# A change to a kernel

A Trainium2 kernel in Tile. Each change is traced through the code before it is run; then its result is given, and at the end why.

## The inputs

From the reference program:

~~~python
kernel_name = 'mk_seq_preln_d2_jaxref_r4_9938b0'
~~~

The reference program's inputs, by name, type and shape:

~~~text
L0_attn_x: float32 [4, 1024, 256]
L0_attn_W_qkv: float32 [256, 768]
L0_attn_W_out: float32 [256, 256]
L0_ffn_gate_w: float32 [256, 8]
L0_ffn_gate_b: float32 [8]
L0_ffn_rw1: float32 [8, 256, 512]
L0_ffn_rb1: float32 [8, 512]
L0_ffn_rw2: float32 [8, 256, 512]
L0_ffn_rb2: float32 [8, 512]
L0_ffn_rw3: float32 [8, 512, 256]
L0_ffn_rb3: float32 [8, 256]
L0_ffn_sw1: float32 [2, 256, 512]
L0_ffn_sb1: float32 [2, 512]
L0_ffn_sw2: float32 [2, 256, 512]
L0_ffn_sb2: float32 [2, 512]
L0_ffn_sw3: float32 [2, 512, 256]
L0_ffn_sb3: float32 [2, 256]
L1_attn_wq: float32 [256, 256]
L1_attn_bq: float32 [256]
L1_attn_wk: float32 [256, 256]
L1_attn_bk: float32 [256]
L1_attn_wv: float32 [256, 256]
L1_attn_bv: float32 [256]
L1_attn_wo: float32 [256, 256]
L1_attn_bo: float32 [256]
L1_attn_gamma: float32 [256]
L1_attn_beta: float32 [256]
L1_ffn_gate_w: float32 [256, 8]
L1_ffn_experts: float32 [8, 256, 256]
~~~

## The kernel

This version passes the check below. Parts that the changes do not touch are left out, as marked.

~~~python
from contextlib import ExitStack
import concourse.bass as bass
import concourse.tile as tile
from concourse import mybir
from concourse._compat import with_exitstack
from concourse.masks import make_identity
F32 = mybir.dt.float32
F32R = mybir.dt.float32r
BF16 = mybir.dt.bfloat16
I32 = mybir.dt.int32
U32 = mybir.dt.uint32
AF = mybir.ActivationFunctionType
ALU = mybir.AluOpType
AX = mybir.AxisListType
PSUM = bass.MemoryType.PSUM
P = 128
D = 256
NB = 4
S = 1024
NT = NB * S // P
UT = 4
UN = UT * P
NU = NT // UT
H = 16
DH = 16
WIN = 64
E = 8
FF = 512
NF = FF // P
CAP = S // E
# ... lines 31 to 67 left out
):
# ... lines 69 to 80 left out
    def mm_on(*args, **kw):
        return on_tensor(nc.tensor.matmul, *args, **kw)
    def turn_on(*args, **kw):
        return on_tensor(nc.tensor.transpose, *args, **kw)
    lines = {"scalar": [], "vector": [], "gpsimd": []}
    def in_line(engine: str, do, *args, **kw):
        with ExitStack() as behind:
            for ins in lines[engine]:
                behind.enter_context(tc.issue_after(ins))
            done = do(*args, **kw)
        lines[engine][:] = [done.ins]
        return done
    const = ctx.enter_context(tc.tile_pool(name="const", bufs=1))
    small = ctx.enter_context(tc.tile_pool(name="small", bufs=3))
    work = ctx.enter_context(tc.tile_pool(name="work", bufs=3))
    banks = ctx.enter_context(ExitStack())
    sets = {}
    def open_banks(**sizes):
        banks.close()
        sets.clear()
        for name, n in sizes.items():
            sets[name] = banks.enter_context(
                tc.tile_pool(name=f"ps_{name}", bufs=n, space=PSUM)
# ... lines 104 to 106 left out
    def two_banks():
        return sets["two"].tile([P, 1024], F32, tag="two", name="two")
# ... lines 109 to 120 left out
    open_banks(one=7, acc=1)
    def one_bank():
        if "one" in sets:
            return lone_bank("one")
        turns.append(0)
        return acc_bank() if len(turns) % 2 else misc_bank()
    turns = []
    x_rows = x_in.rearrange("b s d -> (b s) d")
    out_rows = out.rearrange("b s d -> (b s) d")
    x_t = []
# ... lines 131 to 134 left out
    ident = const.tile([P, P], F32, tag="ident", name="ident")
# ... lines 136 to 145 left out
        base=-DH,
        pattern=[[-32, 4], [0, 32]],
        channel_multiplier=1,
    )
    minus_row = const.tile([P, 1], F32, tag="minus_row", name="minus_row")
    nc.vector.tensor_reduce(minus_row, dsel, AX.X, ALU.max, negate=True)
    wide = const.tile([P, NU, 2, UN], F32, tag="wide", name="wide")
# ... lines 153 to 158 left out
    first_w.append(first_pool.tile([P, NF, D], F32, name="first2"))
# ... lines 160 to 195 left out
        for kc in range(2):
# ... lines 197 to 202 left out
        for kc in range(2):
# ... lines 204 to 212 left out
        across = small.tile([P, P], F32, tag="across", name="across")
        rows = slice(0, 32 * len(tokens))
# ... lines 215 to 217 left out
        rows = slice(0, 32 * n)
# ... lines 219 to 221 left out
        across = gates_across(
            one_bank(), gw,
            [lambda kc, j=j: wide[:, u, kc, j * P : (j + 1) * P] for j in range(UT)],
        )
# ... lines 226 to 282 left out
    with ExitStack() as lc:
        wpool = lc.enter_context(tc.tile_pool(name="a0_w", bufs=1))
# ... lines 285 to 292 left out
        with tc.tile_pool(name="a0_raw", bufs=1) as rpool:
# ... lines 294 to 320 left out
        behind = wpool.tile([P, 1, WIN], I32, name="behind")
# ... lines 322 to 332 left out
        first_row = wpool.tile([P, 1], F32, name="first_row")
# ... lines 334 to 340 left out
        for n, row in enumerate((minus_row, first_row)):
# ... lines 342 to 381 left out
            def turned(j: int):
                xn = xns.pop(u * UT + j)
                tp = misc_bank()
                for kc in range(2):
                    turn_on(tp[:, kc * P : (kc + 1) * P], xn[:, kc * P : (kc + 1) * P], ident)
                nc.scalar.copy(
                    xnT[:, :, j * P : (j + 1) * P],
                    tp[:, : 2 * P].rearrange("p (k t) -> p k t", k=2),
                )
# ... lines 391 to 508 left out
        def weigh(i: int):
# ... lines 510 to 536 left out
            for ab in range(2):
                heads = pt[:, 2 * ab : 2 * ab + 2].rearrange("p r g o c -> p (r g) o c")
                for h in range(2):
                    rows = slice(WIN * h, WIN * h + WIN)
                    for o in range(2):
                        part = heads[rows, :, o]
                        if o == h:
                            nc.gpsimd.affine_select(
                                out=part, in_=part, compare_op=ALU.is_ge, fill=0.0,
                                base=0, pattern=[[0, 8], [1, WIN]], channel_multiplier=-1,
# ... lines 547 to 549 left out
                        else:
                            nc.gpsimd.affine_select(
                                out=part, in_=part, compare_op=ALU.is_ge, fill=0.0,
                                base=-1, pattern=[[0, 8], [-1, WIN]], channel_multiplier=1,
                            )
            return pt
        def sums(i: int, pt, oT_ps):
            v, w = vals.pop(i), mixed.pop(i)
            for g in range(4):
                for o in range(2):
                    for r in range(4):
                        c = g * P + o * WIN
                        mm_on(
# ... lines 563 to 567 left out
                            skip_group_check=True,
# ... lines 569 to 606 left out
                turned_tile(i, xk[i] if i < UT else work.tile([P, D], F32, tag="xn", name="xn"))
# ... lines 608 to 614 left out
                turned_tile(i, work.tile([P, D], F32, tag="xn", name="xn"))
# ... lines 616 to 627 left out
                turned_tile(i, work.tile([P, D], F32, tag="xn", name="xn"))
# ... lines 629 to 645 left out
        for _ in project(0):
# ... lines 647 to 661 left out
        for i in range(NT + LAG + 2):
# ... lines 663 to 682 left out
            if middle:
                next(middle[0])
                late.append(middle.pop())
# ... lines 686 to 693 left out
            if 0 <= last < NT:
                sums(last, pts.pop(last), oT_ps)
                oTs[last] = work.tile([P, 512], F32, tag="oT", name="oT0", bufs=2)
                nc.scalar.copy(oTs[last], oT_ps)
        for _ in early_job:
            pass
        in_turn.clear()
        open_pairs()
    def paced(ins, other):
        tc.add_manual_dep(
            ins,
            other.name,
            mybir.DependencyInfo(mybir.DependencyClass.Sync, mybir.DependencyReason.DATA),
            reason="pace",
        )
    fc = ctx.enter_context(ExitStack())
    fpool = fc.enter_context(tc.tile_pool(name="f1_w", bufs=1))
    fdram = fc.enter_context(tc.tile_pool(name="f1_d", bufs=1, space=bass.MemoryType.DRAM))
    TB = S // P
    SEQS = (range(NB - 1), range(NB - 1, NB))
    gw1 = fpool.tile([P, 2, 32], F32, name="gw1")
    nc.vector.memset(gw1, 0.0)
    nc.sync.dma_start(out=gw1[:, :, :E], in_=gate1_w.rearrange("(k p) e -> p k e", p=P))
    expert_no_i = fpool.tile([P, E], I32, name="expert_no_i")
    nc.gpsimd.iota(expert_no_i, pattern=[[1, E]], base=0, channel_multiplier=0)
# ... lines 719 to 725 stand in the diff
    for b in range(NB):
        nc.gpsimd.dma_start(
            out=y_d[b][:E, :].rearrange("o (p n) -> (o p) n", p=4), in_=none
        )
    ones1 = fpool.tile([P, P], F32, name="ones1")
    nc.gpsimd.memset(ones1, 1.0)
    ffn0 = ExitStack()
    with ExitStack() as lc:
        wpool = ffn0.enter_context(tc.tile_pool(name="f0_w", bufs=1))
        spool = ffn0.enter_context(tc.tile_pool(name="f0_s", bufs=1))
        pool = ffn0.enter_context(tc.tile_pool(name="f0", bufs=2))
        f0pool = pool
        SPARE = 4
        kept = ExitStack()
        kpool = kept.enter_context(tc.tile_pool(name="f0_k", bufs=1))
        dram = fc.enter_context(tc.tile_pool(name="f0_d", bufs=1, space=bass.MemoryType.DRAM))
# ... lines 742 to 745 left out
        order = []
        for n in range(PAIRS):
            order.append((2 * n, 2, n))
            if (n + 1) * (NBLK - PAIRS) // PAIRS > n * (NBLK - PAIRS) // PAIRS:
                n = PAIRS + n * (NBLK - PAIRS) // PAIRS
                order.append((PAIRS + n, 1, n))
# ... lines 752 to 762 left out
        down_i = wpool.tile([P, E], I32, name="down_i")
        nc.gpsimd.iota(down_i, pattern=[[-1, E]], base=E, channel_multiplier=0)
# ... lines 765 to 768 left out
        nc.gpsimd.affine_select(
            out=before_m, in_=before_m, compare_op=ALU.is_ge, fill=0.0,
            base=-1, pattern=[[1, P]], channel_multiplier=-1,
# ... lines 772 to 775 left out
        nc.gpsimd.iota(full_i, pattern=[[P, NT]], base=0, channel_multiplier=0)
# ... lines 777 to 791 left out
        def choose():
            def t2(name):
                return small.tile([P, NT, 1], F32, tag=f"{name}_g", name=name)
            def wide(a):
# ... lines 796 to 852 left out
        for _ in range(2):
            for done in shared(E, first_w, next(first_units)):
                keep(done, 1)
        ps = one_bank()
        pos_ps = ps[:, : (NT + 1) * E].rearrange("p (i e) -> p i e", e=E)
        mm(
            pos_ps[:, :NT, :], lhsT=before_m, rhs=marks, start=True, stop=False,
            skip_group_check=True,
        )
        for i in range(NT):
            mm(
# ... lines 864 to 868 left out
                skip_group_check=True,
# ... lines 870 to 873 left out
        over = wpool.tile([P, E, NT], F32, tag="by_expert", name="over")
# ... lines 875 to 907 left out
        behind = wpool.tile([P, NT, E], F32, tag="by_expert", name="behind")
# ... lines 909 to 914 left out
        slots = []
# ... lines 916 to 959 left out
        for job in todo:
            for done in shared(*job):
# ... lines 962 to 964 left out
                for i, k in rows_left[:many]:
                    sc = nc.gpsimd.indirect_dma_start(
                        out=xs_d[:, :],
                        out_offset=bass.IndirectOffsetOnAxis(ap=slots[k][:, i : i + 1], axis=0),
                        in_=xn_all[i][:, :],
                        in_offset=None,
# ... lines 971 to 997 left out
        def turned_block(xb, nt: int):
            cols = nt * P
# ... lines 1000 to 1012 left out
        def up(xbT, ws, nt: int, n: int):
            cols = nt * P
            glu = pool.tile([P, NF, BT], F32, tag="glu", name="glu_b")
            fs = 512 // cols
            for f0 in range(0, NF, fs):
# ... lines 1018 to 1029 left out
                for ff in range(fs):
                    f = f0 + ff
                    act = pool.tile([P, BT], F32, tag="act", name="act_b", bufs=3)
                    nc.scalar.activation(
# ... lines 1034 to 1036 left out
                        bias=b_blk[0][:, f, n : n + 1],
# ... lines 1038 to 1071 left out
        ahead = fetch_block(*order[0])
        xbT = turned_block(ahead[2], order[0][1])
        last = None
        for m, (t0, nt, n) in enumerate(order):
            ws, b3_t, _ = ahead
            if m + 1 < len(order):
                ahead = fetch_block(*order[m + 1])
            glu = up(xbT, ws, nt, n)
            if m + 1 < len(order):
                xbT = turned_block(ahead[2], order[m + 1][1])
# ... lines 1082 to 1084 left out
            if m < NT:
                paced(
                    nc.gpsimd.tensor_tensor(x_t[m], x_t[m], sb3_b, ALU.add).ins, newest_glu[0]
# ... lines 1088 to 1090 left out
    def wait(n: int):
        for _ in range(n):
            yield 0
    def gate_steps(i0: int, i1: int, bank, lag: int):
        if lag:
            yield from wait(lag)
            roots_aside(i0, i1)
        else:
            roots(i0, i1)
        yield from wait(lag)
        xns = []
        for t in range(i0, i1):
            xn = gpool.tile([P, D], F32, tag="xng", name="xng", bufs=4)
            last_xn[:] = [
                (nc.gpsimd if lag else nc.vector)
                .tensor_scalar(
                    xn, x_t[t], mv_all[:, t, 0:1], rstd_all[:, t : t + 1], ALU.subtract, ALU.mult
# ... lines 1108 to 1114 stand in the diff
        xTs = []
        for j in range(0, i1 - i0, 2):
            pair = xns[j : j + 2]
            ps = bank()
            for h, xn in enumerate(pair):
                for kc in range(2):
                    c = (2 * h + kc) * P
                    turn_on(ps[:, c : c + P], xn[:, kc * P : (kc + 1) * P], ident)
            xT = gpool.tile([P, 4, P], F32, tag="xTg", name="xTg")
            n = 2 * len(pair)
            nc.scalar.copy(xT[:, :n, :].rearrange("p k t -> p (k t)"), ps[:, : n * P])
            xTs += [xT[:, 2 * h : 2 * h + 2, :] for h in range(len(pair))]
            yield 1
        yield from wait(lag)
        across = gates_across(bank(), gw1, [lambda kc, xT=xT: xT[:, kc, :] for xT in xTs])
        yield 1
        yield from wait(lag)
        nc.vector.tensor_scalar(
            gates[:, i0:i1, :],
            gates_down(bank(), across, i1 - i0),
# ... lines 1135 to 1139 left out
    def share_steps(g: int, bank, lag: int):
        n = len(SEQS[g])
        mine = gates[:, SEQS[g][0] * TB : (SEQS[g][-1] + 1) * TB, :]
        by_seq = mine.rearrange("p (b t) e -> p b t e", b=n)
        for _ in range(8):
            part = gpool.tile([P, n, E], F32, tag=f"part{g}", name="part")
            nc.vector.tensor_reduce(part, by_seq.rearrange("p b t e -> p b e t"), AX.X, ALU.add)
            for _ in range(lag):
                yield 0
            ps = bank()
            mm_on(
                ps[:, : n * E], lhsT=ones1, rhs=part.rearrange("p b e -> p (b e)"),
                start=True, stop=True,
            )
            rc = gpool.tile([P, n, 1, E], F32, tag=f"rc{g}", name="rc")
            nc.vector.reciprocal(
                rc[:, :, 0, :], ps[:, : n * E].rearrange("p (b e) -> p b e", b=n)
            )
            nc.vector.tensor_tensor(by_seq, by_seq, rc.to_broadcast([P, n, TB, E]), ALU.mult)
            rsum = gpool.tile([P, n * TB, 1], F32, tag=f"rsum{g}", name="rsum")
            nc.vector.tensor_reduce(rsum[:, :, 0], mine, AX.X, ALU.add)
            nc.vector.reciprocal(rsum, rsum)
            nc.vector.tensor_tensor(
                mine, mine, rsum.to_broadcast([P, n * TB, E]), ALU.mult
# ... lines 1164 to 1170 stand in the diff
        for n in range(32 // E):
            b = seqs[n % len(seqs)]
            nc.vector.tensor_copy(
                by_tile[:, :, n * E : (n + 1) * E], gates[:, b * TB : (b + 1) * TB, :]
            )
        yield 0
        cur = pool.tile([P, 4, S], F32, tag="cur", name="cur", bufs=1)
        for hf in range(2):
            ps = bank()
            for t in range(TB // 2):
                turn_on(
                    ps[:32, t * P : (t + 1) * P], by_tile[:, hf * TB // 2 + t], ident
                )
            nc.vector.tensor_copy(cur[:32, 0, hf * 512 : (hf + 1) * 512], ps[:32, :])
# ... lines 1185 to 1188 left out
        rounds = CAP // 8
        def of_round(k: int):
            return slice(32 * (k // 4), 32 * (k // 4) + 32), k % 4
        def behind(do, *args, **kw):
            return in_line("vector", do, *args, **kw)
        held = []
        for k in range(rounds):
            q, a = of_round(k)
            if held and k % 4 == 1:
                held.pop()()
                yield 1
            behind(nc.vector.max, out=top_v[q, a, :], in_=cur[q, a, :])
            yield 0
            if k + 1 < rounds:
                q1, a1 = of_round(k + 1)
                behind(
                    nc.vector.match_replace,
                    out=cur[q1, a1, :], in_to_replace=top_v[q, a, :], in_values=cur[q, a, :],
# ... lines 1207 to 1216 stand in the diff
                    out=top_i[rows, a, :], in_max=top_v[rows, a, :], in_values=cur[rows, a, :],
                )
# ... lines 1219 to 1240 stand in the diff
            def keep(ps=ps, n=n, part=part, kept=(slot_gate, slot_tok, slot_row)):
                slot_gate, slot_tok, slot_row = kept
                behind(nc.vector.tensor_copy, slot_tok, ps[:, n : 2 * n])
# ... lines 1244 to 1361 stand in the diff
        apool = lc.enter_context(tc.tile_pool(name="a1_e", bufs=2, side="right"))
        dram = lc.enter_context(tc.tile_pool(name="a1_d", bufs=2, space=bass.MemoryType.DRAM))
        HN = S // H
        HU = UN // HN
        NP = NT
        RING = 4
        TOGETHER = (3, 7, 11, 15, 19, 23, 27, 29, 30, 31)
        wv_t = wpool.tile([P, 2, D], F32, name="wv_t")
        nc.sync.dma_start(out=wv_t, in_=wv.rearrange("(k p) e -> p k e", p=P))
        wqk_t = []
        for n, w in enumerate((wq, wk)):
# ... lines 1373 to 1382 left out
        for n, b in enumerate((bq, bk)):
# ... lines 1384 to 1387 left out
        ps = one_bank()
        nc.tensor.transpose(ps[:, :4], b_raw, ident[:4, :4])
# ... lines 1390 to 1398 left out
        HR = 4 * DH
# ... lines 1400 to 1415 left out
        newest = {}
        def project(u: int):
            xnT = normed[u] = apool.tile([P, 2, UN], F32, tag="xnT", name="xnT_a1", bufs=1)
            for jp in range(UT // 2):
                xns = []
                for i in (u * UT + 2 * jp, u * UT + 2 * jp + 1):
                    xn = work.tile([P, D], F32, tag="xn", name="xn")
# ... lines 1423 to 1439 left out
            for n, w_t in enumerate(wqk_t):
# ... lines 1441 to 1451 left out
                for g in range(2):
                    bias = b_col[:, 2 * n + g : 2 * n + g + 1]
# ... lines 1454 to 1493 left out
        def load(p: int):
            u, i = divmod(p, UT)
            q_st, k_st = q_ring[p % RING].bitcast(F32), k_ring[p % RING].bitcast(F32)
            for hh in range(2):
# ... lines 1498 to 1500 left out
                for m in range(2):
                    row = HR * hh + 2 * DH * m
# ... lines 1503 to 1507 left out
        def maxima(p: int, j: int, kk: int, tops):
            q_st, k_st = q_ring[p % RING], k_ring[p % RING]
            if "one" in sets and kk:
                whole, sc = [], bank_pair()
            else:
                two = two_banks().rearrange("p (h c) -> p h c", h=2)
                whole, sc = [two], [two[:, 0], two[:, 1]]
            for hh in range(2):
                rows = slice(HR * hh, HR * hh + HR)
# ... lines 1517 to 1531 left out
        def max_rows(p: int, tops):
            top = small.tile([P, 2 * 8], F32, tag="top", name="top")
# ... lines 1534 to 1553 left out
        def scores(p: int, k: int, rp: int):
            q_st, k_st = q_ring[p % RING], k_ring[p % RING]
            sc = bank_pair()
            cols = slice(rp * 512, (rp + 1) * 512)
            for top in range(2):
                for hh in range(2):
                    rows = slice(HR * hh, HR * hh + HR)
# ... lines 1561 to 1573 left out
        def sums(p: int, k: int, hh: int, pts, oT_ps):
            n = 2 * p + hh
            for r in range(4):
                newest["tensor"] = mm_on(
# ... lines 1578 to 1582 left out
                    skip_group_check=True,
# ... lines 1584 to 1625 left out
        def finish(i0: int, ys):
            n = len(ys)
            lag = 2 if i0 + n < NT else 0
# ... lines 1629 to 1634 left out
            yield from wait(lag)
            rstd = small.tile([P, 4], F32, tag="rstd1", name="rstd1")
            if lag:
                inverse_roots(rstd[:, :n], mv[:, :n, 1])
            else:
                std = small.tile([P, 4], F32, tag="std1", name="std1")
                nc.scalar.activation(std[:, :n], mv[:, :n, 1], AF.Sqrt, bias=eps_t)
                nc.vector.reciprocal(rstd[:, :n], std[:, :n])
            yield from wait(lag)
            for j in range(n):
                x = x_t[i0 + j]
                v = nc.gpsimd if lag else nc.vector
                v.tensor_scalar(
                    ys[j], ys[j], mv[:, j, 0:1], rstd[:, j : j + 1], ALU.subtract, ALU.mult
# ... lines 1649 to 1651 left out
                v.tensor_tensor(x, x, ys[j], ALU.add)
                yield from wait(lag)
            yield from wait(2 * lag)
            for j in range(n):
                note(i0 + j)
                yield 0
            yield from wait(lag)
            gating.append(gate_steps(i0, i0 + n, misc_bank, 2 if lag else 0))
# ... lines 1660 to 1666 stand in the diff
            yield 0
        AHEAD = 12
        KT = 8
        outs, projects, between, gating, sort, aside = [], [], [], [], [], []
        def step(jobs) -> int:
            while jobs:
                did = next(jobs[0], None)
                if did is not None:
                    return did
                jobs.pop(0)
            return 0
        def some(idle: bool):
            with ExitStack() as behind:
                for ins in newest.values():
                    behind.enter_context(tc.issue_after(ins))
# ... lines 1682 to 1685 left out
        def all_of(jobs):
            while jobs:
                step(jobs)
        top_parts, noted = {}, []
        def maxima_step(m: int, kk: int):
            p, j = divmod(m, KT)
# ... lines 1692 to 1696 left out
            if j == KT - 1 and kk == 1:
                if "one" in sets:
                    noted.append(p)
                else:
                    max_rows(p, top_parts.pop(p))
        pools = {"yr": f0pool}
        landing, whole = [], []
        def fetch(i: int, k: int, behind=None):
            yr = pools["yr"].tile(
                [P, D], F32, tag="yr0", name="yr0", bufs=7 if pools["yr"] is f0pool else 4
            )
            ga = nc.gpsimd.indirect_dma_start(
                out=yr[:, :],
                out_offset=None,
                in_=ys_d[:, :],
                in_offset=bass.IndirectOffsetOnAxis(ap=slots[k][:, i : i + 1], axis=0),
# ... lines 1713 to 1716 left out
        def take(lag: int):
            while len(landing) > lag:
                i, k, yr = landing.pop(0)
# ... lines 1720 to 1773 left out
        for _ in beside:
            pass
        ffn0.close()
        gpool = fc.enter_context(tc.tile_pool(name="f1", bufs=2))
# ... lines 1778 to 1788 left out
        for _ in values(0):
# ... lines 1790 to 1795 left out
        before, oT_ps = None, None
        open_banks(one=5, two=1, acc=1)
        in_turn.append("all")
        for s in range(NP * KT + 1):
# ... lines 1800 to 1815 left out
            for half in range(2 if p < NP else 0):
                pts.append(scores(p, k, half))
                maxima_step(s + AHEAD, half)
            for half in range(2 if s else 0):
                sums(*divmod(s - 1, KT), half, before, oT_ps)
            for n in due:
                max_rows(n, top_parts.pop(n))
            for half in range(2):
                some(half == 0 or s + AHEAD >= NP * KT)
            before = pts
            if k == 0 and s:
                oT = work.tile([P, 4, 2, HN], F32, tag="oT", name="oT1", bufs=2)
                nc.scalar.copy(
# ... lines 1829 to 1834 left out
        with tc.issue_after(newest["scalar"]):
            first_root = small.tile([P, NT], F32, tag="std", name="std")
            nc.scalar.activation(first_root[:, :1], eps_t, AF.Sqrt)
        all_of(outs)
        while between or gating or sort or aside:
            for jobs in (between, gating, sort, aside):
                step(jobs)
    with ExitStack() as lc:
        wpool = lc.enter_context(tc.tile_pool(name="f2_w", bufs=1))
        pool = lc.enter_context(tc.tile_pool(name="f2", bufs=2))
        w_all = wide[:, :4].rearrange("p u k t -> p (u k t)").rearrange(
# ... lines 1846 to 2024 stand in the diff
    "L0_ffn_rw1", "L0_ffn_rb1", "L0_ffn_rw2", "L0_ffn_rb2", "L0_ffn_rw3", "L0_ffn_rb3",
    "L0_ffn_sw1", "L0_ffn_sb1", "L0_ffn_sw2", "L0_ffn_sb2", "L0_ffn_sw3", "L0_ffn_sb3",
    "L1_attn_wq", "L1_attn_bq", "L1_attn_wk", "L1_attn_bk", "L1_attn_wv", "L1_attn_bv",
    "L1_attn_wo", "L1_attn_bo", "L1_attn_gamma", "L1_attn_beta",
    "L1_ffn_gate_w", "L1_ffn_experts",
]
_OUTS = [((NB, S, D), "float32")]
def kernel(**inputs):
# ... lines 2033 to 2039 left out
    for name in _INS:
        a = _np.ascontiguousarray(inputs[name])
        arrays[f"in_{name}_dram"] = a
        args.append(nc.dram_tensor(f"in_{name}_dram", a.shape, _mybir.dt.from_np(a.dtype), kind="ExternalInput").ap())
    for i, (shape, dtype) in enumerate(_OUTS):
        dt = _mybir.dt.from_np(_np.dtype(dtype))
        args.append(nc.dram_tensor(f"out_{i}_dram", shape, dt, kind="ExternalOutput").ap())
# ... lines 2047 to 2049 left out
    got = tuple(r.results[0][f"out_{i}_dram"] for i in range(len(_OUTS)))
    return got[0]
~~~

## The check

Each version is built for the chip and then run in the instruction-level simulator with its race detector on. The run must end, and the outputs must be finite and agree with the reference within bounds. A version can fail by a data race, a semaphore race, a deadlock, NaN or inf, wrong values, a read of memory that it has not written, or a refusal by the build. The simulator fills memory that was never written with NaN and refuses most reads of bytes that still belong to an earlier tile. Tile gives a tile its slot at its first write; tiles of one tag take their slots in the order in which the code first writes them, while other ready work may be reordered; a deadlock over slots is found when the kernel is built. The race detector takes semaphore waits and drains, with what follows from them, as order. Queue order serves between TensorE's matmuls and transposes, except in the row-tile case below; on another engine it does not order a compute instruction's write after an earlier compute instruction's read, whatever the distance. It also counts as data races, when nothing orders them, two engines on one PSUM bank and 32-partition quadrant, reads included; two matmuls from different row tiles of one tiling mode into one bank and quadrant; and two Pool instructions in which different Q7 cores both read or both write the same 16 partitions, the cores being counted from each operand's start partition. A wait on an engine's compute instruction covers its earlier compute instructions. Most reads of SBUF or PSUM bytes last written under another tensor's name are refused, padding included.

## Change 1, to the kernel above

~~~diff
--- before.py
+++ after.py
@@ -719,7 +719,7 @@
     expert_no = fpool.tile([P, 1, E], F32, name="expert_no")
     nc.vector.tensor_copy(expert_no[:, 0, :], expert_no_i)
     gates = fpool.tile([P, NT, E], F32, name="gates")
-    xn_d = [fdram.tile([S, D], F32, name=f"xn_d{b}") for b in range(NB)]
+    xn_d = [fdram.tile([S, 2 * D], F32, name=f"xn_d{b}") for b in range(NB)]
     y_d = [fdram.tile([(1 + CAP) * E, D], F32, name=f"y_d{b}") for b in range(NB)]
     none = fpool.tile([4 * E, D // 4], F32, name="none")
     nc.gpsimd.memset(none, 0.0)
@@ -1108,7 +1108,10 @@
                 )
                 .ins
             ]
-            nc.gpsimd.dma_start(out=xn_d[t // TB][(t % TB) * P : (t % TB + 1) * P, :], in_=xn)
+            rows = xn_d[t // TB][(t % TB) * P : (t % TB + 1) * P, :]
+            (nc.gpsimd if lag else nc.sync).dma_start(out=rows[:, :D], in_=xn)
+            nc.sync.dma_start(out=rows[:, D:], in_=x_t[t])
+            nc.sync.dma_start(out=out_rows[t * P : (t + 1) * P, :], in_=x_t[t])
             xns.append(xn)
             yield 0
         yield from wait(2 * lag)
@@ -1164,7 +1167,7 @@
             )
             yield 1
     last_xn = []
-    def choose_parts(g: int, bank, after, parts: int):
+    def choose_parts(g: int, bank, groups):
         pool, seqs = gpool, SEQS[g]
         nr = len(seqs) * E
         by_tile = pool.tile([P, TB, 32], F32, tag="by_tile", name="by_tile", bufs=1)
@@ -1207,10 +1210,10 @@
                     imm_value=-1.0,
                 )
                 yield 0
-            if (k + 1) % (rounds // parts):
+            part = next((n for n, js in enumerate(groups) if k == 4 * js[-1] + 3), None)
+            if part is None:
                 continue
-            part = (k + 1) * parts // rounds - 1
-            rows = slice(part * P // parts, (part + 1) * P // parts)
+            rows = slice(32 * groups[part][0], 32 * groups[part][-1] + 32)
             for a in range(4):
                 behind(
                     nc.vector.max_index,
@@ -1219,22 +1222,18 @@
                 yield 0
             behind(nc.vector.tensor_copy, top_f[rows], top_i[rows])
             ps = bank()
-            n = nr // parts
+            each = nr // 4
+            n = each * len(groups[part])
             for k0, top in enumerate((top_v, top_f)):
-                for j in range(part * 4 // parts, (part + 1) * 4 // parts):
-                    q = slice(32 * j, 32 * j + 32)
-                    for h in range(parts):
-                        row = 64 * h + 32 * (j % 2) if parts == 2 else 32 * j
-                        with ExitStack() as order:
-                            if part:
-                                order.enter_context(tc.issue_after(newest["ranks"]))
-                            mm_on(
-                                ps[row : row + 32, k0 * n : (k0 + 1) * n],
-                                lhsT=top[q].rearrange("p a i -> p (a i)"),
-                                rhs=ident[q, 32 * j + h : 32 * j + nr : parts],
-                                start=True,
-                                stop=True,
-                            )
+                for m, j in enumerate(groups[part]):
+                    for r in range(4):
+                        mm_on(
+                            ps[32 * r : 32 * r + 32, k0 * n + m * each : k0 * n + (m + 1) * each],
+                            lhsT=top[rows].rearrange("p a i -> p (a i)"),
+                            rhs=ident[rows, 32 * j + r : 32 * j + nr : 4],
+                            start=True,
+                            stop=True,
+                        )
             slot_gate = pool.tile([P, n], F32, name=f"slot_gate{g}{part}", bufs=1)
             slot_tok = pool.tile([P, n], F32, name=f"slot_tok{g}{part}", bufs=1)
             slot_row = pool.tile([P, n], I32, name=f"slot_row{g}{part}", bufs=1)
@@ -1244,118 +1243,57 @@
                 behind(nc.vector.tensor_copy, slot_row, slot_tok)
                 nc.scalar.copy(slot_gate, ps[:, :n])
                 chosen[g, part] = kept
-                after()
             if k + 1 < rounds:
                 held.append(keep)
             else:
                 keep()
             yield 1
-    def take_rows(slots, columns, pool, behind=None):
-        xgs = []
-        for b, n in columns:
-            xg = pool.tile([P, D], F32, tag="xg", name="xg", bufs=24)
-            got = in_line(
-                "gpsimd", nc.gpsimd.indirect_dma_start,
-                out=xg[:, :],
-                out_offset=None,
-                in_=xn_d[b][:, :],
-                in_offset=bass.IndirectOffsetOnAxis(ap=slots[2][:, n : n + 1], axis=0),
-            )
-            if behind is not None:
-                paced(got.ins, behind)
-            xgs.append(xg)
-        return xgs
-    def turned(xgs, pool):
+    def scaled(xgs, slots, c: int, pool):
         ps = one_bank()
         for h, xg in enumerate(xgs):
+            by_gate = pool.tile([P, P], F32, tag="by_gate", name="by_gate", bufs=4)
+            in_line(
+                "scalar", nc.scalar.activation,
+                by_gate, ident, AF.Copy, scale=slots[0][:, c + h : c + h + 1],
+            )
             for kc in range(2):
-                c = (2 * h + kc) * P
-                turn_on(ps[:, c : c + P], xg[:, kc * P : (kc + 1) * P], ident)
+                mm_on(
+                    ps[:, (2 * h + kc) * P : (2 * h + kc + 1) * P],
+                    lhsT=xg[:, kc * P : (kc + 1) * P],
+                    rhs=by_gate,
+                    start=True,
+                    stop=True,
+                )
         xgT = pool.tile([P, 4, P], F32, tag="xgT", name="xgT", bufs=3)
         in_line("scalar", nc.scalar.copy, xgT.rearrange("p k t -> p (k t)"), ps)
         return xgT
-    def slots_of(b: int, e: int, first: int, n: int):
-        return y_d[b].rearrange("(r e) d -> e r d", e=E)[e, 1 + first : 1 + first + n, :]
-    def experts_on(g: int, columns, pool, w_all):
-        slot_gate = chosen[g, 0][0]
-        depth = 10
-        xgs = take_rows(chosen[g, 0], columns[:depth], pool)
-        def turn(m: int):
-            xgT = turned(xgs[m : m + 2], pool)
-            more = columns[m + depth : m + depth + 2]
-            if more:
-                xgs.extend(take_rows(chosen[g, 0], more, pool, lines["scalar"][0]))
-            return xgT
-        ahead = turn(0)
-        yield 0
-        for m in range(0, len(columns), 2):
-            xgT = ahead
-            if m + 2 < len(columns):
-                ahead = turn(m + 2)
-                yield m
-            ps = two_banks()
-            for h in range(2):
-                for kc in range(2):
+    def new_rows(xgs, xgT, pool, w_all):
+        ps = two_banks()
+        for h, xg in enumerate(xgs):
+            mm_on(
+                ps[:, h * D : (h + 1) * D], lhsT=ident, rhs=xg[:, D:],
+                start=(h == 0), stop=False, skip_group_check=True,
+            )
+        for h in range(2):
+            here = slice(h * D, (h + 1) * D)
+            for kc in range(2):
+                for r in range(4):
+                    strip = slice(32 * r, 32 * r + 32)
                     mm_on(
-                        ps[:, h * D : (h + 1) * D],
-                        lhsT=xgT[:, 2 * h + kc, :],
-                        rhs=w_all[:, (m + h) % E, kc, :],
-                        start=(kc == 0),
+                        ps[strip, here],
+                        lhsT=xgT[:, 2 * h + kc, strip],
+                        rhs=w_all[:, r + 4 * h, kc, :],
+                        start=False,
                         stop=(kc == 1),
+                        skip_group_check=True,
                     )
-            for h in range(2):
-                b, e = divmod(m + h, E)
-                yg = pool.tile([P, D], F32, tag="yg", name="yg", bufs=4)
-                in_line(
-                    "scalar", nc.scalar.activation,
-                    yg, ps[:, h * D : (h + 1) * D], AF.Copy,
-                    scale=slot_gate[:, m + h : m + h + 1],
-                )
-                nc.sync.dma_start(out=slots_of(SEQS[g][b], e, 0, CAP), in_=yg)
-            yield m
-    def half_experts(g: int, part: int, m: int, xgT, pool, w_all):
-        slot_gate = chosen[g, part][0]
-        ps = two_banks()
-        for c in range(2):
-            for kc in range(2):
-                for h in range(2):
-                    half = slice(64 * h, 64 * h + 64)
-                    mm_on(
-                        ps[half, c * D : (c + 1) * D],
-                        lhsT=xgT[:, 2 * c + kc, half],
-                        rhs=w_all[:, 2 * (m + c) + h, kc, :],
-                        start=(kc == 0),
-                        stop=(kc == 1),
-                    )
-        for c in range(2):
-            yg = pool.tile([P, D], F32, tag="yg", name="yg", bufs=4)
-            in_line(
-                "scalar", nc.scalar.activation,
-                yg, ps[:, c * D : (c + 1) * D], AF.Copy, scale=slot_gate[:, m + c : m + c + 1]
-            )
-            for h in range(2):
-                newest["outputs"] = nc.sync.dma_start(
-                    out=slots_of(SEQS[g][0], 2 * (m + c) + h, 64 * part, 64),
-                    in_=yg[64 * h : 64 * h + 64, :],
-                ).ins
-    def backs(b: int, src_row, pool, adds: bool):
-        rows = []
-        for t in range(TB):
-            i = b * TB + t
-            yr = pool.tile([P, D], F32, tag="yr", name="yr", bufs=2 * TB) if adds else x_t[i]
-            in_line(
-                "gpsimd", nc.gpsimd.indirect_dma_start,
-                out=yr[:, :],
-                out_offset=None,
-                in_=y_d[b][:, :],
-                in_offset=bass.IndirectOffsetOnAxis(ap=src_row[:, t : t + 1], axis=0),
-                compute_op=ALU.bypass if adds else ALU.add,
-            )
-            rows.append((x_t[i], yr))
-        return rows
-    def put(b: int):
-        for i in range(b * TB, (b + 1) * TB):
-            nc.sync.dma_start(out=out_rows[i * P : (i + 1) * P, :], in_=x_t[i])
+        made = []
+        for h in range(2):
+            row = pool.tile([P, D], F32, tag="row", name="row", bufs=14)
+            in_line("scalar", nc.scalar.copy, row, ps[:, h * D : (h + 1) * D])
+            made.append(row)
+        return made
+    chosen = {}
     chosen = {}
     with ExitStack() as lc:
         wpool = lc.enter_context(tc.tile_pool(name="a1_w", bufs=1, side="right"))
@@ -1660,7 +1598,7 @@
             if i0 + n == len(SEQS[0]) * TB:
                 gating.append(share_steps(0, misc_bank, 2))
                 gating.append(then(lambda: sort.append(
-                    choose_parts(0, misc_bank, lambda: None, 1)
+                    choose_parts(0, misc_bank, [range(4)])
                 )))
         def then(f):
             f()
@@ -1846,179 +1784,173 @@
             "p (e k f) -> p e k f", e=E, k=2
         )
         nc.sync.dma_start(out=w_all, in_=experts.rearrange("e (k p) f -> p e k f", p=P))
-        place_i = wide[:, 4].rearrange("p k t -> p (k t)").bitcast(I32)
-        paced(
+        later_i = wpool.tile([P, 2 * P], I32, name="later_i")
+        nc.gpsimd.iota(
+            later_i.rearrange("p (h r n) -> p h r n", h=2, r=4),
+            pattern=[[4, 2], [1, 4], [E, 32]], base=0, channel_multiplier=0,
+        )
+        own_i = wpool.tile([P, 2], I32, name="own_i")
+        for r in range(4):
+            nc.gpsimd.iota(
+                own_i[32 * r : 32 * r + 32], pattern=[[4, 2]], base=r, channel_multiplier=E
+            )
+        own = wpool.tile([P, 2], F32, name="own")
+        nc.gpsimd.tensor_copy(own, own_i)
+        later_n = wpool.tile([P, 2 * P], F32, name="later_n")
+        nc.gpsimd.tensor_copy(later_n, later_i)
+        later = wpool.tile([P, 2, 2 * P], F32, name="later")
+        for h in range(2):
+            nc.gpsimd.tensor_scalar(
+                later[:, h], later_n, own[:, h : h + 1], None, ALU.is_gt
+            )
+        n0 = len(SEQS[0])
+        first_row = [wpool.tile([P, 4, 2 * n0], F32, name="first_row0"),
+                     wpool.tile([P, 4, 2], F32, name="first_row1")]
+        for b in range(n0):
+            nc.gpsimd.memset(first_row[0][:, :, 2 * b : 2 * b + 2], float(b * S))
+        nc.gpsimd.memset(first_row[1], float(n0 * S))
+        def rows_of_slots(b: int, slots, c: int):
+            xgs = []
+            for h in range(2):
+                xg = pool.tile([P, 2 * D], F32, tag="xg", name="xg", bufs=16)
+                in_line(
+                    "gpsimd", nc.gpsimd.indirect_dma_start,
+                    out=xg[:, :],
+                    out_offset=None,
+                    in_=xn_d[b][:, :],
+                    in_offset=bass.IndirectOffsetOnAxis(
+                        ap=slots[2][:, c + h : c + h + 1], axis=0
+                    ),
+                )
+                xgs.append(xg)
+            return xgs
+        lost, to_row = {}, {}
+        def beaten(g: int, part: int, c: int):
+            slots = chosen[g, part]
+            n = slots[1].shape[1]
+            if (g, part) not in lost:
+                lost[g, part] = wpool.tile([P, n], F32, name=f"lost{g}{part}")
+                to_row[g, part] = wpool.tile([P, n], I32, name=f"to_row{g}{part}")
+            ps = one_bank()
+            for h in range(2):
+                mm_on(
+                    ps[:, h * P : (h + 1) * P],
+                    lhsT=slots[1][:, c + h : c + h + 1].to_broadcast([P, P]),
+                    rhs=ident,
+                    start=True,
+                    stop=True,
+                )
+            for h in range(2):
+                same = pool.tile([P, 2 * P], F32, tag="same", name="same")
+                in_line(
+                    "vector", nc.vector.scalar_tensor_tensor,
+                    same, ps[:, : 2 * P], slots[1][:, c + h : c + h + 1], later[:, h],
+                    ALU.is_equal, ALU.mult, accum_out=lost[g, part][:, c + h : c + h + 1],
+                )
+        def aims(g: int, part: int, c: int, n: int):
+            cols = slice(c, c + n)
+            first = first_row[g].rearrange("p j n -> p (j n)")[:, cols]
+            mine = lost[g, part][:, cols]
             in_line(
-                "gpsimd", nc.gpsimd.iota, place_i, pattern=[[1, S]], base=0, channel_multiplier=0
-            ).ins,
-            last_xn[0],
-        )
-        place = wide[:, 5].rearrange("p k t -> p (k t)")
-        in_line("gpsimd", nc.gpsimd.tensor_copy, place, place_i)
-        whole_col = wpool.tile([P, E, E], BF16, name="whole_col")
-        half_col = wpool.tile([P, 2, E // 2, E], BF16, name="half_col")
-        nc.gpsimd.memset(whole_col, 0.0)
-        nc.gpsimd.memset(half_col, 0.0)
-        slot_i = wpool.tile([P, E], I32, name="slot_i")
-        nc.gpsimd.iota(slot_i, pattern=[[0, E]], base=1, channel_multiplier=1)
-        nc.gpsimd.tensor_scalar(
-            whole_col.rearrange("p n e -> p (n e)")[:, :: E + 1], slot_i, 0.5 * E, None, ALU.mult
-        )
-        for h in range(2):
-            half_i = wpool.tile([P, 2, E // 2], I32, name=f"half_i{h}")
-            nc.gpsimd.iota(
-                half_i, pattern=[[64, 2], [0, E // 2]], base=1 - 64 * h, channel_multiplier=1
-            )
-            half = slice(64 * h, 64 * h + 64)
-            for part in range(2):
-                nc.gpsimd.tensor_scalar(
-                    half_col.rearrange("p n m e -> p n (m e)")[half, part, h :: E + 2],
-                    half_i[half, part, :], 0.5 * E, None, ALU.mult,
-                )
-        n0 = len(SEQS[0])
-        sums_to = wpool.tile([32 * (n0 - 1) + E, 1 + S], F32, name="sums_to")
-        last_sums = wpool.tile([E, 1 + S], F32, name="last_sums")
-        e_i = wpool.tile([E, 1], I32, name="e_i")
-        nc.gpsimd.iota(e_i, pattern=[[0, 1]], base=E * CAP * (CAP + 1) // 4, channel_multiplier=1)
-        for rows in [sums_to[32 * b : 32 * b + E] for b in range(n0)] + [last_sums]:
-            nc.gpsimd.tensor_scalar(rows[:, 0:1], e_i, -1.0, None, ALU.mult)
-        e_part = wpool.tile([P, E], F32, name="e_part")
-        nc.gpsimd.tensor_scalar(e_part, expert_no[:, 0], 1.0 / P, None, ALU.mult)
-        def half_less(g: int, part: int):
-            tok = chosen[g, part][1]
-            less = wpool.tile([P, tok.shape[1]], F32, name=f"half_less{g}{part}")
-            nc.vector.tensor_scalar(less, tok, -1.0, 0.5, ALU.mult, ALU.add)
-            return less
-        def sign(less, n: int):
-            hot = pool.tile([P, S], BF16, tag="hot", name="hot", bufs=6)
-            in_line("scalar", nc.scalar.activation, hot, place, AF.Sign, bias=less[:, n : n + 1])
-            return hot
-        def halves_on(ps, lhsT, rhs, start: bool, stop: bool):
-            for hf in range(2):
-                newest["ranks"] = mm_on(
-                    ps[:, hf * 512 : (hf + 1) * 512],
-                    lhsT=lhsT,
-                    rhs=rhs[:, hf * 512 : (hf + 1) * 512],
-                    start=start,
-                    stop=stop,
-                ).ins
-        def turned_sums(rows, mine):
-            ps = one_bank()
-            for n in range(2):
-                for t in range(TB):
-                    c = (n * TB + t) * E
-                    turn_on(
-                        ps[:, c : c + E], rows[:, t * P + n : (t + 1) * P + n], ident[mine, mine]
-                    )
-            before = pool.tile([P, TB * E], F32, tag="before", name="before")
-            in_line("scalar", nc.scalar.copy, before, ps[:, : TB * E])
-            return ps, before
-        def sources(ps, before):
-            key = pool.tile([P, TB, E], F32, tag="key", name="key")
+                "vector", nc.vector.scalar_tensor_tensor,
+                mine, mine, float(NB * S), first, ALU.mult, ALU.add,
+            )
             in_line(
                 "vector", nc.vector.tensor_tensor,
-                key.rearrange("p t e -> p (t e)"), ps[:, TB * E : 2 * TB * E], before, ALU.subtract
-            )
-            src_row = pool.tile([P, TB], I32, tag="src_row", name="src_row")
-            in_line("vector", nc.vector.tensor_reduce, src_row, key, AX.X, ALU.max)
-            return src_row
+                to_row[g, part][:, cols], mine, chosen[g, part][1][:, cols], ALU.add,
+            )
+        newest_rows = {}
+        def put_rows(b: int, g: int, part: int, c: int, made):
+            done = []
+            for h, row in enumerate(made):
+                sc = in_line(
+                    "gpsimd", nc.gpsimd.indirect_dma_start,
+                    out=out_rows[:, :],
+                    out_offset=bass.IndirectOffsetOnAxis(
+                        ap=to_row[g, part][:, c + h : c + h + 1], axis=0
+                    ),
+                    in_=row[:, :],
+                    in_offset=None,
+                    bounds_check=NB * S - 1,
+                    oob_is_err=False,
+                )
+                tc.declare_no_dep(sc.ins, group="to_out", reason="slots differ")
+                tc.add_to_no_dep_group("to_out", sc.ins)
+                for ins in newest_rows.get(b, []):
+                    paced(sc.ins, ins)
+                done.append(sc.ins)
+            newest_rows[b] = done
         in_turn.append("all")
-        less0 = half_less(0, 0)
-        rank0 = two_banks()
-        jobs = experts_on(0, [(n // E, n) for n in range(n0 * E)], pool, w_all)
-        hots, done = [], [0]
-        def one_sign():
-            hots.append(sign(less0, len(hots)))
-        def sum_signs():
-            while done[0] < len(hots):
-                n = done[0]
-                done[0] += 1
-                b, e = divmod(n, E)
-                ps = rank0[32 * b : 32 * b + E]
-                if e == 0 and b:
-                    halves_on(ps, e_part, place, True, False)
-                halves_on(ps, whole_col[:, e, :], hots[n], False, e == E - 1)
-        def ranks(b: int):
-            mine = slice(32 * b, 32 * b + E)
-            in_line("scalar", nc.scalar.copy, sums_to[mine, 1:], rank0[mine, :])
-            return turned_sums(sums_to[mine], mine)
-        halves_on(rank0[:E], e_part, place, True, False)
-        for n, _ in enumerate(share_steps(1, one_bank, 0)):
-            next(jobs)
-            sum_signs()
-            one_sign()
-        choose = choose_parts(1, one_bank, lambda: None, 2)
+        pairs = [(b, 2 * (n0 * j + b)) for j in range(4) for b in range(n0)]
+        slots0 = chosen[0, 0]
+        xgs0 = {}
+        DEPTH = 7
+        def ask(m: int):
+            if m < len(pairs):
+                xgs0[m] = rows_of_slots(pairs[m][0], slots0, pairs[m][1])
+        def give(m: int):
+            b, c = pairs[m]
+            put_rows(b, 0, 0, c, made.pop(m))
+        made, turned = {}, {}
+        def turn(m: int):
+            turned[m] = scaled(xgs0[m], slots0, pairs[m][1], pool)
+        def make(m: int):
+            made[m] = new_rows(xgs0.pop(m), turned.pop(m), pool, w_all)
+        for m in range(DEPTH):
+            ask(m)
+        for m in range(4):
+            beaten(0, 0, pairs[m][1])
+        next_pair = 4
+        for n, at in enumerate(share_steps(1, one_bank, 1)):
+            if not at:
+                if next_pair < len(pairs):
+                    beaten(0, 0, pairs[next_pair][1])
+                    next_pair += 1
+                continue
+            m, odd = divmod(n // 2, 2)
+            if odd:
+                make(m)
+            else:
+                turn(m)
+        for m in range(next_pair, len(pairs)):
+            beaten(0, 0, pairs[m][1])
+        aims(0, 0, 0, 2 * len(pairs))
+        choose = choose_parts(1, one_bank, [range(3), range(3, 4)])
         def go_on(n: int):
             for _ in range(n):
                 next(choose, None)
-        def pair_of_experts():
-            go_on(3)
-            next(jobs, None)
-            sum_signs()
-            one_sign()
-            next(jobs, None)
-            one_sign()
-        go_on(3)
-        sum_signs()
-        at = ranks(0)
-        go_on(1)
-        for _ in range(2):
-            pair_of_experts()
-        backs(0, sources(*at), pool, False)
-        for _ in range(2):
-            pair_of_experts()
-        sum_signs()
-        at = ranks(1)
-        pair_of_experts()
-        go_on(1)
-        rows1 = sources(*at)
-        for _ in range(3):
-            pair_of_experts()
-        put(0)
+        go_on(4)
+        for m in range(4):
+            give(m)
+            ask(m + DEPTH)
+        for m in range(4, len(pairs)):
+            turn(m)
+            go_on(2)
+            make(m)
+            go_on(1)
+            give(m)
+            ask(m + DEPTH)
+        def last_pairs(part: int, cs):
+            b, slots = NB - 1, chosen[1, part]
+            xgs = [rows_of_slots(b, slots, c) for c in cs]
+            for c in cs:
+                beaten(1, part, c)
+                if not part:
+                    go_on(1)
+            aims(1, part, cs[0], 2 * len(cs))
+            rows = []
+            for c, xg in zip(cs, xgs):
+                rows.append(new_rows(xg, scaled(xg, slots, c, pool), pool, w_all))
+                if not part:
+                    go_on(2)
+            for c, row in zip(cs, rows):
+                put_rows(b, 1, part, c, row)
         while (1, 0) not in chosen:
             go_on(1)
-        less = half_less(1, 0)
-        xgs = take_rows(chosen[1, 0], [(NB - 1, m) for m in range(E // 2)], pool)
-        adds = backs(1, rows1, pool, True)
-        for _ in jobs:
-            pass
-        sum_signs()
-        at = ranks(2)
-        rank1 = two_banks()[:E]
-        halves_on(rank1, e_part, place, True, False)
-        def last_signs(part: int):
-            for m in range(E // 2):
-                halves_on(
-                    rank1, half_col[:, part, m, :], sign(less, m), False,
-                    part == 1 and m == E // 2 - 1,
-                )
-        go_on(6)
-        adds += backs(2, sources(*at), pool, True)
-        last_signs(0)
-        for m in range(0, E // 2, 2):
-            half_experts(1, 0, m, turned(xgs[m : m + 2], pool), pool, w_all)
-            go_on(4)
+        last_pairs(0, (0, 2, 4))
         while (1, 1) not in chosen:
             go_on(1)
-        less = half_less(1, 1)
-        xgs = take_rows(chosen[1, 1], [(NB - 1, m) for m in range(E // 2)], pool)
-        last_signs(1)
-        def add(rows):
-            for x, yr in rows:
-                in_line("vector", nc.vector.tensor_tensor, x, x, yr, ALU.add)
-        add(adds)
-        put(1)
-        xgT = turned(xgs[:2], pool)
-        half = S // 2
-        in_line("scalar", nc.scalar.copy, last_sums[:, 1 : 1 + half], rank1[:, :half])
-        in_line("vector", nc.vector.tensor_copy, last_sums[:, 1 + half :], rank1[:, half:])
-        half_experts(1, 1, 0, xgT, pool, w_all)
-        at = turned_sums(last_sums, slice(0, E))
-        half_experts(1, 1, 2, turned(xgs[2:], pool), pool, w_all)
-        add(backs(NB - 1, sources(*at), pool, True))
-        with tc.issue_after(newest["outputs"]):
-            for b in range(2, NB):
-                put(b)
+        last_pairs(1, (0,))
 _INS = [
     "L0_attn_x", "L0_attn_W_qkv", "L0_attn_W_out",
     "L0_ffn_gate_w", "L0_ffn_gate_b",
~~~

### Trace

1. Hunks in order.
- 719: `xn_d` rows widen to `2 * D`.
- 1108: `gate_steps` writes `xn` to `rows[:, :D]`, and `x_t[t]` to `rows[:, D:]` and `out_rows`.
- 1164, 1207: `choose_parts` takes `groups`; `part` and `rows` come from them.
- 1219: slot matmuls use `top[rows]`, four column tiles, one bank.
- 1244: `take_rows`, `turned`, `experts_on`, `half_experts`, `backs`, `put` go. `scaled` (tags `by_gate`, `xgT`; `one_bank`) and `new_rows` (`two_banks`, tag `row`, 14 bufs) come.
- 1660: group 0 is called with `[range(4)]`.
- 1846: new `later`, `own`, `first_row`, `xg` (16 bufs), `beaten`, `aims`, `put_rows` scattering into `out_rows`; new driver loops.

2. DRAM writes. Both halves of every `xn_d` row are written for each `t` before the gathers; no DMA casts, so the Sync queue is legal. The base `out_rows` write is a tracked write of `out`. `declare_no_dep` with group `to_out` holds only scatters, so each scatter still follows it.

3. `part`. `rounds` = 128/8 = 16. Group 0: `k == 15`, rows 0:128. Group 1: `js[-1]` = 2 gives k = 11, rows 0:96; `js[-1]` = 3 gives k = 15, rows 96:128. Round 11 writes `cur` strip 3 and leaves strips 0 to 2 for `max_index`. The held `keep` runs at k = 13.

4. Slot matmuls. Group 0: nr = 24, each = 6, n = 24, columns up to 48. `rhs` columns `32j+r : 32j+24 : 4` give 6 rows: index i is row r+4i, so sequence i//2, expert r+4(i%2). Column m·6+2b+h equals `2 * (n0 * j + b)` + h, matching `pairs`. Are there different row tiles in one bank? Every matmul of a part uses the same `rows`, so no; the four outputs are column tiles. Every matmul has `start=True, stop=True` and nothing accumulates, so cleared bits leave data intact. Do `lhsT` rows hold unwritten data? `by_tile` fills all 32 columns and rounds run on 32 rows; in group 1, part 0 reads only strips 0 to 2, all finished. Group 1: each = 2, n = 6 then 2, matching `(0, 2, 4)` and `(0,)`. Part 1 has 32 rows at partition 96, which the Trainium skill, "TensorE: Matmul & The Clock Gate", lists among the tile starts 0/32/64/96.

5. `scaled`. `by_gate` is diag(gate), `xgT` = xg.T·diag(gate). All 512 columns are written before the copy.

6. `new_rows` bits. Both halves, columns 0:512, lie in one bank. The h = 0 identity matmul has `start=True` over 128 partitions. By the Trainium skill, "PSUM — Partial Sum Buffer", this clears the bank's bits on all four quadrants, so h = 1 with `start=False` overwrites columns 256:512 and sets them. Strip matmuls then add, with expert `r + 4 * h` as in step 4. The result is x + gate·(xn·W). Both copies are on ScalarE.

7. Winner rule. `later_i` at column (h', r', n') is 4h'+r'+8n'. Each `own_i` slice counts its channel from the slice start, as the passing `affine_select` on `heads[rows]` with `base=0` does at partition 64, giving r+4h+8n. `lost` counts equal tokens with a larger key, so the largest rank·8+e wins. The removed code reduced `key` by `ALU.max` over (1+rank)·8+e, the same order. Across pairs, larger j has larger rank, and `paced(sc.ins, ins)` puts each pair after the previous pair of its sequence. Within a pair, one winner per token keeps indices unique. Losers get at least 4096, above `bounds_check` 4095; the largest is 255·4096+4095, exact in fp32. `to_broadcast([P, P])` through `ident` puts token q in column q.

8. New Pool instructions. `later_i` iota and copies start at partition 0 on all operands. The four `own_i` iotas write partitions 0:32, 32:64, 64:96, 96:128. Counted from the start partition, each uses cores 0 and 1, but on different partitions of `own_i`. Is the rule about tensors or partitions? The check names the same 16 partitions touched by different cores: iota r = 1 writes partitions 32 to 47 with core 0, while `later_i` iota or the `first_row` memsets write partitions 32 to 47 with core 2, with no data dependency. The removed code held the same shape: `tensor_scalar` on `half_col[64:128]` and `sums_to[32b:]` beside full memsets and iotas. That alone does not close it. For the same bytes, `tensor_copy(own, own_i)` depends on all four iotas and gets Tile's waits. For unrelated tiles, whether the builder adds a wait is not shown in the printed lines; this stays a possible race.

9. Driver, `share_steps(1, one_bank, 1)`. Each of 8 rounds yields 0 then 1. Even n: `beaten` for pairs 4 to 11. Odd n: n = 1 turn(0), 3 make(0), 5 turn(1), up to 15 make(3). Then `aims` covers 24 columns, all written.

10. Slots. `xg`: ask 0 to 6 takes 14 of 16. After make(0 to 3), give(0), ask(7) fills 16; ask 8, 9, 10 reuse slots of pairs 0 to 2, already released. In the loop, ask(11) follows make(4). `last_pairs(0)` takes 6 after all makes. `row`: 8 tiles are held until give(0 to 3), below 14; later at most 6+2. Releases need the scatters, which need `aims` on VectorE, chained before `choose`. The Pool chain order: give(4) waits for make(4), whose gather came earlier. ask(11) precedes give(5), and needs only a free slot. In `last_pairs`, gathers wait on `slot_row` from the vector chain, which needs no later Pool work. ScalarE chain: `row` copies wait on earlier scatters only. No cycle appears.

11. Space. `xg` is 16×2 KiB = 32 KiB against the old `xg` 24 KiB plus `yr` 16 and `hot` 12. `row` adds 14 KiB against `yg` 4. `later*` adds 4 KiB, `by_gate` 2, `same` 2; `sums_to`, `last_sums` free 8. New total about 54 KiB, old about 64.

12. Operands in `beaten`. One PSUM tensor input, one SBUF input, SBUF pointer scalar, all at partition 0. `same` is written and never read; both writes of a slot are tracked by Tile. A stride-0 `lhsT` in fp32: the Trainium skill does not say it is refused. `tensor_scalar` with `is_gt` on GpSimd touches SBUF only. `to_row` receives exact integers.

13. Scatter ordering. Scatters of different sequences, and the two of one pair, share the `out_rows` access pattern without order but write disjoint rows at run time. Same-sequence pairs carry `DependencyClass.Sync` edges to both earlier scatters; older pairs follow by transitivity.

14. Weighing. No certain fault was found. The possible ones are a Pool-core race at the `own_i` slices, a race among scatters, and a builder refusal of the 96-row or broadcast operand. The riskiest new access is overlapping scatters into `out_rows`, closed by `paced(sc.ins, ins)`. The forecast is a pass.

Verdict before the run: it passes the check (chance of passing: 62 in 100).

### Result

The version failed with a data race.

~~~text
RaceCondition: Single-core race (core 0)
WRITE(out_0_dram) without proper synchronization with prior op WRITE(out_0_dram) that updates DMASW4_49 to 400, but this WRITE only waited on DMASW4_49 >= 384. Both are SDMA packets (numbered per (queue, engine) ring, over the whole run, in the order their producers registered them): prior is packet #196 on SWDGE queue 0 (qPoolDynamic) engine 9; current is packet #203 on SWDGE queue 0 (qPoolDynamic) engine 1: different SDMA engines of one queue, and nothing but a waited semaphore orders packets across engines. Remedy: wait the earlier DMA's semaphore before issuing the later one, or keep every [cut]
Prior Instruction I-24047 :  PL DMACopy wait:S[Activation_49]>=1810 out=[dt.float32@out_0_dram_set:[[256, 4096], [1, 256]]] in=[dt.float32@row_24039_set:[[256, 128], [1, 256]], dt.int32@to_row00_23616_set+9:[[24, 128], [1, 1]], R[Pool_val_4095_24045]] queue=qPoolDynamic mode=Copy oob_is_err=False cce_op=AluOpType.bypass single_packet=False ant_dge_precooked=False  update:S[DMASW4_49]+=16
Current Instruction I-24181 :  PL DMACopy wait:S[Activation_49]>=1824 out=[dt.float32@out_0_dram_set:[[256, 4096], [1, 256]]] in=[dt.float32@row_24174_set:[[256, 128], [1, 256]], dt.int32@to_row00_23616_set+14:[[24, 128], [1, 1]], R[Pool_val_4095_24179]] queue=qPoolDynamic mode=Copy oob_is_err=False cce_op=AluOpType.bypass single_packet=False ant_dge_precooked=False  update:S[DMASW3_49]+=16
~~~

## Trying a fix

The message names two scatters of `out_rows`. The prior one reads `to_row00` column 9, so it is pair 4 (c = 8, h = 1); the current one reads column 14, pair 7 (c = 14, h = 0). `3 * j + b` is 4 and 7, so both are sequence 1, whose slots may repeat a token across pairs. `paced` names both scatters of pair 4, yet no wait for the prior's 400 on DMASW4_49 exists. The wait for 384 is only the count before it. Both scatters are in group `to_out`; likely its exemption drops the manual edge too. The reason "slots differ" is false across pairs. A repair can supply a semaphore wait. Taking scatters out of the group lets Tile order overlapping writes, and covers `last_pairs` as well. The message's remedy is cut.

~~~diff
--- before.py
+++ after.py
@@ -1875,6 +1875,4 @@
                     oob_is_err=False,
                 )
-                tc.declare_no_dep(sc.ins, group="to_out", reason="slots differ")
-                tc.add_to_no_dep_group("to_out", sc.ins)
                 for ins in newest_rows.get(b, []):
                     paced(sc.ins, ins)
~~~

Without the group, each scatter's declared output covers all of `out_rows`, so Tile should make it wait for the previous scatter's full count; `paced` stays beside that. The order follows the Pool line, so no cycle and no extra tile arises: `row` keeps 14 buffers. The risks are that the manual edge failed for another reason while `out` is not tracked, and wrong values or a later race that this stop hid. Chance of passing: 76 in 100.

The patched version passed the check.

The pass confirms that putting the scatters back under Tile's ordering closes the race; it was not run on a chip. It does not show whether the group had cancelled the manual edge, since the tracked edges came back in the same edit. The patch cures the fault but adds more order than needed: scatters of one pair and of different sequences now wait for each other, and that overlap is given up.

## Why change 1 failed

The rule that decides the case is in the message: nothing but a waited semaphore orders packets across engines. The Trainium skill, "DMA: Bandwidth & Descriptors", agrees, so on a chip the older row could land last. Before the change `put` wrote each `out_rows` row once, after `sources` had chosen one winner per token with `ALU.max`, so no two writes met there.

The trace in hindsight. Step 13 went wrong: "Same-sequence pairs carry `DependencyClass.Sync` edges to both earlier scatters". Step 7 ("`paced(sc.ins, ins)` puts each pair after the previous pair") and step 14 ("closed by `paced(sc.ins, ins)`") rest on it. The trace found the right access, then assumed that a manual edge to a DMA on the same queue becomes a wait on its completion semaphore.

Two printed facts left that open. The edge joins two members of a group declared free of dependency three lines above the `paced` call. The passing kernel's printed `paced` calls target `newest_glu[0]`, `lines["scalar"][0]` and `last_xn[0]`; the last two are visibly compute instructions, and none is shown in a no-dep group. Step 2 noted that `to_out` holds the scatters but checked only the base write.

The other possible faults listed in steps 8 and 14 (the `own_i` iotas, the 96-row operand, the broadcast `lhsT`) stand unchanged in the patched version, which passed.

To carry over. Where DMA writes that can hit the same bytes, such as indirect scatters, are declared free of dependency on each other, check that those that overlap are still ordered by a wait on the earlier DMA's completion semaphore, made by the later one or by work that it follows. A manual edge between two members of one no-dep group is not evidence of that wait.
